# A change to a kernel

A Trainium2 kernel in raw Bass. Each change is traced through the code before it is run; then its result is given, and at the end why.

## The inputs

From the reference program:

~~~python
kernel_name = 'mk_xattn_seq_d2_seqx_r4_7123b8'
~~~

The reference program's inputs, by name, type and shape:

~~~text
x: float32 [8, 112, 512]
ctx_2048: float32 [8, 375, 512]
mask_Bx1xSxS2_ff0: float32 [8, 1, 112, 375]
L0_xattn_Wq: float32 [512, 512]
L0_xattn_bq: float32 [512]
L0_xattn_Wk: float32 [512, 128]
L0_xattn_bk: float32 [128]
L0_xattn_Wv: float32 [512, 128]
L0_xattn_bv: float32 [128]
L0_xattn_Wo: float32 [512, 512]
L0_xattn_bo: float32 [512]
L0_xattn_gamma: float32 [512]
L0_xattn_beta: float32 [512]
L1_xattn_ln1_scale: float32 [512]
L1_xattn_ln1_offset: float32 [512]
L1_xattn_wq1: float32 [512, 2048]
L1_xattn_bq1: float32 [2048]
L1_xattn_wk1: float32 [512, 2048]
L1_xattn_bk1: float32 [2048]
L1_xattn_wv1: float32 [512, 2048]
L1_xattn_bv1: float32 [2048]
L1_xattn_wo1: float32 [2048, 512]
L1_xattn_bo1: float32 [512]
L1_xattn_bias_k1: float32 [1, 1, 16, 128]
L1_xattn_bias_v1: float32 [1, 1, 16, 128]
L1_xattn_ln2_scale: float32 [512]
L1_xattn_ln2_offset: float32 [512]
L1_xattn_wq2: float32 [512, 2048]
L1_xattn_bq2: float32 [2048]
L1_xattn_wk2: float32 [512, 2048]
L1_xattn_bk2: float32 [2048]
L1_xattn_wv2: float32 [512, 2048]
L1_xattn_bv2: float32 [2048]
L1_xattn_wo2: float32 [2048, 512]
L1_xattn_bo2: float32 [512]
L1_xattn_bias_k2: float32 [1, 1, 16, 128]
L1_xattn_bias_v2: float32 [1, 1, 16, 128]
L1_xattn_ln_mlp_scale: float32 [512]
L1_xattn_ln_mlp_offset: float32 [512]
L1_xattn_w_fc1: float32 [512, 2048]
L1_xattn_b_fc1: float32 [2048]
L1_xattn_w_fc2: float32 [2048, 512]
L1_xattn_b_fc2: float32 [512]
~~~

## The kernel

This version passes the check below. Parts that the changes do not touch are left out, as marked.

~~~python
from contextlib import ExitStack
import concourse.bass as bass
from concourse import mybir
F32 = mybir.dt.float32
F32R = mybir.dt.float32r
ALU = mybir.AluOpType
ACT = mybir.ActivationFunctionType
AX_X = mybir.AxisListType.X
P = 128
B, L, S, D = 8, 112, 375, 512
HALVES = 2
HB = B // HALVES
T = HB * L
DC = D // P
SC = 3
KC = S // SC
SK = S + 1
NH0, HD0 = 32, 16
C0 = 4
HPC = NH0 // C0
KV2 = 2
ATT = 2
NH1, HD1 = 16, 128
G1 = 4
HPG = NH1 // G1
# ... lines 26 to 30 left out
PJ, SCR, TP = 3, 2, 2
PJ_C = HB * SC
PJ_CU = 15
PJ_W0 = PJ_C + C0 * PJ_CU
PJ_A = PJ_W0 + 6
PJ_GU = HPG + HB * (HPG + SC) + HB
PJ_AU = 6 + G1 * PJ_GU
PJ_M = PJ_A + ATT * PJ_AU
# ... lines 39 to 45 stand in the diff
MID_M = MID_A + ATT * MID_AU
MID_H = MID_M + HB + MLPG * HPG
K_UNIT = (1, 10, 11, 12)
PLACED = 2
SC_CU, SC_GU = HB * HPC, HB * HPG
SC_A = C0 * SC_CU
SC_H = SC_A + ATT * G1 * SC_GU
TP_CU = HB * HPC + HB
TP_A = C0 * TP_CU
TP_H = TP_A + ATT * G1 * SC_GU
O_A = C0 * HB
O_H = O_A + ATT * G1 * HB
WQ_H = C0 + ATT * G1 + MLPG
WK_H = C0 + ATT * G1
# ... lines 60 to 63 left out
RAW_W0 = RAW_C + 2 * C0
# ... lines 65 to 68 left out
assert PJ_H % PJ == 0 and PJ_A % PJ == 0 and PJ_GU % PJ == 0 and PJ_MU % PJ == 0
assert RAW_C % 2 == 0 and RAW_W0 % 2 == 0
PRM_LN = ATT * G1 * 16
PRM_B1 = PRM_LN + 3 * 8
# ... lines 73 to 82 stand in the diff
    bv_lo_dram = nc.dram_tensor("bv_lo_scratch", (ATT * G1, GW), F32, kind="Internal").ap()
    with ExitStack() as ctx:
        def sb(name, shape, dt=F32):
            return ctx.enter_context(nc.sbuf_tensor(name, shape, dt))
        def sem(name):
            return ctx.enter_context(nc.semaphore(name))
        ctx_hi = sb("ctx_hi", [P, DC, HB, SK], F32R)
        ctx_lo = sb("ctx_lo", [P, DC, HB, SK], F32R)
        h_hi = sb("h_hi", [P, DC, T], F32R)
        h_lo = sb("h_lo", [P, DC, T], F32R)
        qo_hi = sb("qo_hi", [P, 2 * HPG, T], F32R)
        qo_lo = sb("qo_lo", [P, 2 * HPG, T], F32R)
        k_hi = sb("k_hi", [P, HPG, SK], F32R)
        k_lo = sb("k_lo", [P, HPG, SK], F32R)
        v_hi = sb("v_hi", [P, SC * GW], F32R)
        v_lo = sb("v_lo", [P, SC * GW], F32R)
        probs = sb("probs", [P, HPG, 384])
        pt_hi = sb("pt_hi", [P, HPG, SC * L], F32R)
        pt_lo = sb("pt_lo", [P, HPG, SC * L], F32R)
# ... lines 102 to 106 left out
        o_nat = sb("o_nat", [P, HPC, HD0])
        prm = sb("prm", [P, PRM_N])
        cur = sb("cur", [P, 16])
        ln_cur = sb("ln_cur", [P, 8])
        neg_max = sb("neg_max", [P, HPC])
        row_sum = sb("row_sum", [P, 2, HPC])
        inv_sum = sb("inv_sum", [P, HPC])
# ... lines 114 to 118 left out
        probs_flat = probs[:].rearrange("p h n -> p (h n)")
        tmp = [probs_flat[:, 512 * i:512 * i + 512] for i in range(3)]
        xa = xacc[:].rearrange("p (b n) -> p b n", b=HB)
        mask_v = xacc[0:L, 0:HB * S].rearrange("p (b n) -> p b n", b=HB)
        q0_f32 = xacc[:, 1536:1536 + T]
# ... lines 124 to 129 stand in the diff
            "p (n k e) -> p n k e", k=KV2, e=2 * HD0)
        wv_flat = [w["v"][:].rearrange("p c n -> p (c n)") for w in (w_hi, w_lo)]
        ot0 = [w[:, 0:C0 * T].rearrange("p (c t) -> p c t", c=C0) for w in wv_flat]
        flat = {n: [w[n][:].rearrange("p c n -> p (c n)") for w in (w_hi, w_lo)] for n in "qkvo"}
        pj = [ctx.enter_context(nc.psum_tensor(f"pj{i}", [P, 512], F32)) for i in range(PJ)]
# ... lines 135 to 140 stand in the diff
        o_ready, o_mid, o_free = sem("o_ready"), sem("o_mid"), sem("o_free")
        max_ready, exp_ready = sem("max_ready"), sem("exp_ready")
        inv_ready, norm_ready = sem("inv_ready"), sem("norm_ready")
        raw_ready = [sem("raw_ready0"), sem("raw_ready1")]
# ... lines 145 to 150 left out
        q0_ready, v0c_ready, kbias_hi = sem("q0_ready"), sem("v0c_ready"), sem("kbias_hi")
        o_sum, o_inv, o_nat_ready = sem("o_sum"), sem("o_inv"), sem("o_nat_ready")
# ... lines 153 to 163 left out
        def _(sp):
# ... lines 165 to 167 left out
            def load(half_use, n, src, shape):
                slot = n % 2
                dst = raw[:, slot, 0:shape[0] * shape[1]]
                if shape[0] > 1:
                    dst = dst.rearrange("p (c n) -> p c n", c=shape[0])
# ... lines 173 to 277 left out
        def _(pe):
# ... lines 279 to 283 left out
            def transpose(dst, src, parts):
                return nc.tensor.transpose(dst, src, ident[0:parts, 0:parts])
            def q_stage(base, use, unit, width=GW):
                for h in range(width // P):
                    pe.wait_ge(pj_free, base + unit + h + 1)
                    for c in range(DC):
# ... lines 290 to 293 left out
                        last = three(pj[(unit + h) % PJ][:, 0:T], lhs,
                                     (h_hi[:, c, :], h_lo[:, c, :]), c == 0, c == DC - 1)
                    last.then_inc(pj_ready, 1)
            def out_stage(base, use, unit, src, ready, pad=1):
                for b in range(HB):
                    ready(b)
                    pe.wait_ge(pj_free, base + unit + b + 1)
                    for h in range(HPG):
                        if b == 0:
                            pe.wait_ge(w_ready["o"], use * DC + h + 1)
                        last = three(pj[(unit + b) % PJ][0:L, :],
# ... lines 305 to 307 left out
            def ln_stage(base, unit, nl):
                for b in range(HB):
                    pe.wait_ge(xn_ready, nl * HB + b + 1)
                    pe.wait_ge(pj_free, base + unit + b + 1)
                    for c in range(DC):
                        last = transpose(pj[(unit + b) % PJ][:, c * L:(c + 1) * L],
                                         tmp[0][0:L, c * P:(c + 1) * P], L)
                    last.then_inc(pj_ready, 3 if b == HB - 1 else 1)
            pe.wait_ge(setup_dve, 1)
            with pe.Fori(0, HALVES) as hf:
                pjb = hf * PJ_H
                for b in range(HB):
                    pe.wait_ge(ctx_ready, hf * (HB * DC) + (b + 1) * DC)
                    for s in range(SC):
                        unit = b * SC + s
                        pe.wait_ge(pj_free, pjb + unit + 1)
                        if unit == 0:
                            pe.wait_ge(w_ready["v"], hf * WV_H * DC + DC)
                        for c in range(DC):
                            last = three(pj[unit % PJ][0:KC, 0:P],
                                         [t[:, c, b, s * KC:(s + 1) * KC] for t in (ctx_hi, ctx_lo)],
                                         [f[:, c * P:(c + 1) * P] for f in flat["v"]],
                                         c == 0, c == DC - 1)
                        last.then_inc(pj_ready, 1)
                pe.wait_ge(tok_ready, hf * DC + DC)
                pe.sem_inc(pe_passed, 1)
                with pe.Fori(0, C0) as c8:
                    cpj = pjb + c8 * PJ_CU + PJ_C
                    csc = hf * SC_H + c8 * SC_CU
# ... lines 337 to 351 stand in the diff
                            if j == 0:
                                pe.wait_ge(pj_free, cpj + 1 + PJ)
                            pe.wait_ge(pj_free, cpj + unit + 1)
                            for e in range(2):
# ... lines 356 to 413 stand in the diff
                        pe.wait_ge(tp_free, hf * TP_H + TP_A + TP)
                out_stage(pjb + PJ_W0, hf * WO_H, 0, ot0, ready0, pad=3)
                with pe.Fori(0, ATT) as a:
                    apj = pjb + a * PJ_AU + PJ_A
                    ln_stage(apj, 0, hf * NL + a)
                    pe.wait_ge(pj_free, apj + 6 + PJ)
                    pe.sem_inc(pe_passed, 1)
                    with pe.Fori(0, G1) as g:
                        ag = a * G1 + g
                        gpj = apj + g * PJ_GU + 6
                        gsc = hf * SC_H + ag * SC_GU + SC_A
                        gtp = hf * TP_H + ag * SC_GU + TP_A
                        go = hf * O_H + ag * HB + O_A
                        use_k, use_v = hf * WK_H + ag + C0, hf * WV_H + ag + 1
                        def keys1(b, h):
                            unit = HPG + b * (HPG + SC) + h
                            pe.wait_ge(pj_free, gpj + unit + 1)
                            for c in range(DC):
                                if b == 0 and h == 0:
                                    pe.wait_ge(w_ready["k"], use_k * DC + c + 1)
                                last = three(pj[unit % PJ][:, 0:SK],
# ... lines 435 to 438 left out
                        def values1(b, s):
                            unit = HPG + b * (HPG + SC) + HPG + s
                            pe.wait_ge(pj_free, gpj + unit + 1)
                            for c in range(DC):
                                if b == 0 and s == 0:
                                    pe.wait_ge(w_ready["v"], use_v * DC + c + 1)
                                last = three(pj[unit % PJ][0:KC, :],
# ... lines 446 to 448 left out
                            last.then_inc(pj_ready, 1)
                        def scores1(b, h):
                            n = b * HPG + h
                            if h == 0:
                                pe.wait_ge(pj_free, gpj + HPG + b * (HPG + SC) + HPG + PJ)
                            pe.wait_ge(exp_ready, gsc + n + 1)
                            three(scores[n % SCR][0:L, 0:SK],
                                  [q[:, h, b * L:(b + 1) * L] for q in (qo_hi, qo_lo)],
                                  (k_hi[:, h, :], k_lo[:, h, :]), True, True).then_inc(sc_ready, 1)
                        def transpose1(b, h):
                            n = b * HPG + h
                            pe.wait_ge(norm_ready, (hf * ATT * G1 + ag) * SC_GU + n + 1)
                            pe.wait_ge(tp_free, gtp + n + 1)
                            for s in range(SC):
                                last = transpose(tp[n % TP][0:KC + 1, s * L:(s + 1) * L],
                                                 probs[0:L, h, s * KC:(s + 1) * KC + 1], L)
                            last.then_inc(tp_ready, 1)
                        def weigh1(b):
                            if b == 0:
                                pe.wait_ge(bvrow_in, (hf * ATT * G1 + ag) * 32 + 32)
                            pe.wait_ge(pj_free, gpj + HPG + (b + 1) * (HPG + SC) + PJ)
                            pe.wait_ge(o_free, go + b + 1)
                            for h in range(HPG):
                                pe.wait_ge(tp_free, gtp + b * HPG + h + 1 + TP)
                                for s in range(SC):
                                    n = KC + 1 if s == SC - 1 else KC
                                    last = three(o_ps[:, h * L:(h + 1) * L],
                                                 [v[0:n, s, h * P:(h + 1) * P] for v in v1],
                                                 [q[0:n, h, s * L:(s + 1) * L] for q in (pt_hi, pt_lo)],
                                                 s == 0, s == SC - 1)
                            last.then_inc(o_ready, 1)
                        q_stage(gpj, hf * WQ_H + ag + C0, 0)
# ... lines 481 to 497 left out
                            scores1(b, 3)
                            values1(b, 2)
                        for h in range(HPG):
                            transpose1(HB - 1, h)
                        weigh1(HB - 1)
                        def ready1(b):
                            pe.wait_ge(o_free, go + b + 1 + 1)
                        out_stage(gpj, hf * WO_H + ag + 1, PJ_GU - HB,
                                  [q[:, HPG:2 * HPG, :] for q in (qo_hi, qo_lo)], ready1)
                ln_stage(pjb + PJ_M, 0, hf * NL + ATT)
                pe.wait_ge(pj_free, pjb + PJ_M + 6 + PJ)
                pe.sem_inc(pe_passed, 1)
                with pe.Fori(0, MLPG) as m:
                    mpj = pjb + m * PJ_MU + (PJ_M + 6)
                    q_stage(mpj, hf * WQ_H + m + (C0 + ATT * G1), 0)
                    def ready2(b):
                        if b == 0:
                            pe.wait_ge(pj_free, mpj + HPG + PJ)
                    out_stage(mpj, hf * WO_H + m + (1 + ATT * G1), HPG,
                              [q[:, 0:HPG, :] for q in (qo_hi, qo_lo)], ready2, pad=2)
        @block.scalar
        def _(act):
            def move(dst, src, ready, n, bias=None, mid=None):
                act.wait_ge(ready, n)
                if bias is None:
                    i = nc.scalar.activation(dst, src, ACT.Copy)
                else:
                    i = nc.scalar.activation(dst, src, ACT.Identity, bias=bias)
                if mid is not None:
                    i.then_inc(mid, 1)
            def ln_std(nn, which):
                act.wait_ge(ln_chain, nn * 9 + 8)
                nc.scalar.activation(std[0:L, :], mean_var[0:L, :, 1], ACT.Sqrt,
                                     bias=eps[0:L, which:which + 1]).then_inc(std_ready, 1)
            def ln_stage(nl):
                for b in range(HB):
                    act.wait_ge(ln_t, (nl * HB + b + 1) * 4)
                    nc.scalar.activation(h_hi[:, :, b * L:(b + 1) * L],
                                         tmp[1][:, 0:T].rearrange("p (c l) -> p c l", c=DC),
                                         ACT.Copy).then_inc(pj_mid, 1)
            act.wait_ge(setup_bv, 3)
            act.dma_start(bv_hi_dram, pt_hi[:].rearrange("p h n -> p (h n)")[0:8, 0:GW].bitcast(F32)).then_inc(setup_dma, 16)
            act.dma_start(bv_lo_dram, pt_lo[:].rearrange("p h n -> p (h n)")[0:8, 0:GW].bitcast(F32)).then_inc(setup_dma, 16)
            act.wait_ge(setup_dma, 80)
            act.sem_inc(out_done, 16)
            act.wait_ge(setup_pool, 2)
            for s in w_free.values():
                act.sem_inc(s, 1)
            with act.Fori(0, HALVES) as hf:
                pjb = hf * PJ_H
                act.wait_ge(out_done, hf * 16 + 16)
                act.dma_start(mask_v, mask[bass.ds(hf * HB, HB), :, :].rearrange("b p n -> p b n")).then_inc(mask_in, 16)
                for b in range(HB):
                    for s in range(SC):
                        unit = b * SC + s
                        move(v0[0][0:KC, unit, :], pj[unit % PJ][0:KC, 0:P], pj_ready, pjb + unit + 1,
                             mid=pj_mid)
                with act.Fori(0, C0) as c8:
                    cpj = pjb + c8 * PJ_CU + PJ_C
                    csc = hf * SC_H + c8 * SC_CU
                    ctp = hf * TP_H + c8 * TP_CU
# ... lines 559 to 568 stand in the diff
                        nc.scalar.activation(probs[0:L, h, 0:S], probs[0:L, h, 0:S], ACT.Exp,
                                             bias=neg_max[0:L, j:j + 1], scale=-1.0,
# ... lines 571 to 606 stand in the diff
                act.dma_start(probs_flat[0:L, :], rows_in[0:1, 0:3 * D].partition_broadcast(L)).then_inc(rows_ready, 16)
                ln_std(hf * 4, 0)
                with act.Fori(0, ATT) as a:
                    apj = pjb + a * PJ_AU + PJ_A
                    act.wait_ge(post_ln, hf * 12 + 12)
                    act.dma_start(tmp[2][0:L, :], rows_in[0:1, bass.ds((a + 3) * D, D)].partition_broadcast(L)).then_inc(rows_ready, 16)
                    ln_std(hf * 4 + a + 1, 1)
                    ln_stage(hf * NL + a)
                    with act.Fori(0, G1) as g:
                        ag = a * G1 + g
                        gpj = apj + g * PJ_GU + 6
                        gsc = hf * SC_H + ag * SC_GU + SC_A
                        gtp = hf * TP_H + ag * SC_GU + TP_A
                        go = hf * O_H + ag * HB + O_A
                        gg = hf * ATT * G1 + ag
                        def values1(b, s):
                            unit = HPG + b * (HPG + SC) + HPG + s
                            move(v1[0][0:KC, s, :], pj[unit % PJ][0:KC, :], pj_ready, gpj + unit + 1,
                                 mid=pj_mid)
                            if b == HB - 1 and s == SC - 1:
                                act.sem_inc(w_free["v"], 1)
                        def keys1(b, h):
                            unit = HPG + b * (HPG + SC) + h
                            move(k_hi[:, h, 0:S], pj[unit % PJ][:, 0:S], pj_ready, gpj + unit + 1,
                                 bias=cur[:, 4 + h:5 + h], mid=pj_mid)
                            if b == HB - 1 and h == HPG - 1:
                                act.sem_inc(w_free["k"], 1)
                        def exps1(b, h):
                            n = b * HPG + h
                            act.wait_ge(max_ready, gsc + n + 1 + SCR)
                            nc.scalar.activation(probs[0:L, h, 0:SK], scores[n % SCR][0:L, 0:SK], ACT.Exp,
                                                 bias=neg_max[0:L, h:h + 1],
# ... lines 639 to 643 left out
                        def out1(b):
                            act.wait_ge(o_ready, go + b + 1)
                            for h in range(HPG):
                                i = nc.scalar.activation(qo_hi[:, HPG + h, b * L:(b + 1) * L],
                                                         o_ps[:, h * L:(h + 1) * L], ACT.Identity,
                                                         bias=cur[:, 12 + h:13 + h])
# ... lines 650 to 698 left out
        def _(dve):
            def lo_of(dst, src, hi, mid, n, signal, k=1, bias=None):
                dve.wait_ge(mid, n)
                if bias is None:
                    i = nc.vector.tensor_tensor(dst, src, hi.bitcast(F32), ALU.subtract)
                else:
                    i = nc.vector.scalar_tensor_tensor(dst, src, bias, hi.bitcast(F32), ALU.add, ALU.subtract)
                i.then_inc(signal, k)
# ... lines 707 to 716 left out
            def ln_stage(base, unit, nn, nl, mid0, par):
# ... lines 718 to 727 left out
                for b in range(HB):
# ... lines 729 to 731 left out
                    for c in range(DC):
                        nc.vector.tensor_scalar(tmp[1][:, c * L:(c + 1) * L], bank[:, c * L:(c + 1) * L],
                                                ln_cur[:, c:c + 1], ln_cur[:, 4 + c:5 + c],
                                                ALU.mult, ALU.add).then_inc(ln_t, 1)
                    if b + 1 < HB:
                        normed(b + 1)
                    lo_of(h_lo[:, :, b * L:(b + 1) * L], tmp[1][:, 0:T].rearrange("p (c l) -> p c l", c=DC),
                          h_hi[:, :, b * L:(b + 1) * L], pj_mid, mid0 + b + 1, pj_free,
                          3 if b == HB - 1 else 1)
            def out_stage(base, unit, pad=1):
                for b in range(HB):
                    dve.wait_ge(pj_ready, base + unit + b + 1)
                    if b == HB - 1:
                        dve.sem_inc(w_free["o"], 1)
                    nc.vector.tensor_tensor(xa[0:L, b, :], pj[(unit + b) % PJ][0:L, :], xa[0:L, b, :],
                                            ALU.add).then_inc(pj_free, pad if b == HB - 1 else 1)
            def q_stage(base, mid0, done0):
                for h in range(HPG):
                    dve.wait_ge(pj_mid, mid0 + h + 1)
                    nc.vector.tensor_copy(qo_hi[:, h, :], tmp[h % 3][:, 0:T]).then_inc(qh_done, 1)
                    lo_of(qo_lo[:, h, :], tmp[h % 3][:, 0:T], qo_hi[:, h, :], qh_done, done0 + h + 1, pj_free)
            dve.wait_ge(setup_pool, 2)
            dve.sem_inc(pj_free, PJ)
            dve.sem_inc(max_ready, SCR)
            dve.sem_inc(exp_ready, SCR)
            dve.sem_inc(tp_free, TP)
            dve.sem_inc(o_free, 1)
            dve.wait_ge(setup_dma, 48)
            q1 = prm[:, 0:PRM_LN].rearrange("p (j e) -> p j e", e=16)[:, :, 0:HPG]
            nc.vector.tensor_scalar(q1, q1, SCALE1, None, ALU.mult).then_inc(setup_dve, 1)
            q0 = prm[:, PRM_C:PRM_N].rearrange("p (c e) -> p c e", e=3)[:, :, 0]
            nc.vector.tensor_scalar(q0, q0, SCALE0, None, ALU.mult).then_inc(setup_dve, 1)
            rows8 = xa[0:ATT * G1, :, :]
            nc.vector.tensor_tensor(rows8[:, 2, :], rows8[:, 0, :], rows8[:, 1, :], ALU.subtract).then_inc(setup_bv, 1)
            dve.wait_ge(setup_bv, 1)
            row_hi = pt_hi[:].rearrange("p h n -> p (h n)")[0:8, 0:GW]
            row_lo = pt_lo[:].rearrange("p h n -> p (h n)")[0:8, 0:GW]
            nc.vector.tensor_copy(row_hi, rows8[:, 2, :]).then_inc(setup_bv, 1)
            dve.wait_ge(setup_bv, 2)
            nc.vector.tensor_tensor(row_lo, rows8[:, 2, :], row_hi.bitcast(F32), ALU.subtract).then_inc(setup_bv, 1)
            dve.wait_ge(setup_dve, 2)
            with dve.Fori(0, HALVES) as hf:
                pjb = hf * PJ_H
                midb = hf * MID_H
                dve.wait_ge(pj_free, pjb + PJ)
                nc.vector.memset(place_sel.bitcast(F32), 0.0).then_inc(sel_zero, 1)
                dve.wait_ge(sel_zero, hf + 1)
                for kv in range(KV2):
                    heads = ident[:, kv * 64:kv * 64 + 64].rearrange("p (j d) -> p j d", d=HD0)
                    for e in range(2):
                        for r in range(2):
                            at = 64 * kv + 32 * r + 16 * e
                            nc.vector.tensor_copy(place_sel[:, e, 4 * kv:4 * kv + 4, at:at + HD0], heads)
                for b in range(HB):
                    for s in range(SC):
                        unit = b * SC + s
                        lo_of(v0[1][0:KC, unit, :], pj[unit % PJ][0:KC, 0:P], v0[0][0:KC, unit, :],
                              pj_mid, midb + unit + 1, pj_free)
                with dve.Fori(0, C0) as c8:
                    cpj = pjb + c8 * PJ_CU + PJ_C
                    cmid = midb + c8 * MID_CU + MID_C
                    csc = hf * SC_H + c8 * SC_CU
                    ctp = hf * TP_H + c8 * TP_CU
                    co = hf * O_H + c8 * HB
# ... lines 796 to 820 stand in the diff
                        lo_of(dst[1], tp[n % TP][:, 0:L], dst[0], tp_mid, ctp + n + 1, tp_free,
                              bias=cur[:, 2:3])
                    dve.wait_ge(pj_ready, cpj + 1)
                    dve.wait_ge(pj_free, cpj + PJ)
                    dve.wait_ge(tp_free, ctp + TP)
                    nc.vector.tensor_copy(cur[:, 0:3], prm[:, bass.ds(c8 * 3 + PRM_C, 3)]).then_inc(cur_ready, 1)
                    dve.wait_ge(q0_ready, cc + 1)
                    nc.vector.tensor_copy(q0_split[0], q0_f32).then_inc(q0_hi, 1)
# ... lines 829 to 867 stand in the diff
                for b in range(HB):
                    nc.vector.tensor_tensor(xa[0:L, b, :], xa[0:L, b, :], tmp[0][0:L, :], ALU.add).then_inc(bias_added, 1)
                dve.wait_ge(bias_added, hf * 16 + 4)
                out_stage(pjb + PJ_W0, 0, pad=3)
                dve.sem_inc(w_free["v"], 1)
                dve.wait_ge(pj_free, pjb + PJ_A + PJ)
                ln_stats(hf * 4)
                for b in range(HB):
                    nc.vector.tensor_scalar(xa[0:L, b, :], xa[0:L, b, :], mean_var[0:L, b, 0:1],
                                            rstd[0:L, b:b + 1], ALU.subtract, ALU.mult).then_inc(post_ln, 1)
                for k, op in ((1, ALU.mult), (2, ALU.add)):
# ... lines 879 to 882 left out
                dve.sem_inc(dve_passed, 1)
                with dve.Fori(0, ATT) as a:
                    apj = pjb + a * PJ_AU + PJ_A
                    amid = midb + a * MID_AU + MID_A
                    dve.wait_ge(pj_free, apj + PJ)
                    ln_stage(apj, 0, hf * 4 + a + 1, hf * NL + a, amid,
                             prm[:, bass.ds(a * 8 + PRM_LN, 8)])
                    with dve.Fori(0, G1) as g:
                        ag = a * G1 + g
# ... lines 892 to 895 left out
                        go = hf * O_H + ag * HB + O_A
# ... lines 897 to 901 left out
                        def values1(b, s):
                            unit = HPG + b * (HPG + SC) + HPG + s
                            lo_of(v1[1][0:KC, s, :], pj[unit % PJ][0:KC, :], v1[0][0:KC, s, :], pj_mid,
                                  gmid + unit + 1, pj_free)
                        def max1(b, h):
                            n = b * HPG + h
                            dve.wait_ge(sc_ready, gsc + n + 1)
                            nc.vector.tensor_reduce(neg_max[0:L, h:h + 1], scores[n % SCR][0:L, 0:SK], AX_X,
                                                    ALU.max, negate=True).then_inc(max_ready, 1)
                        def norm1(b, h):
                            n = b * HPG + h
                            dve.wait_ge(exp_ready, gsc + n + 1 + SCR)
                            nc.vector.reciprocal(inv_sum[0:L, h:h + 1], row_sum[0:L, 0, h:h + 1]).then_inc(inv_ready, 1)
                            dve.wait_ge(inv_ready, gg + n + 1)
                            nc.vector.tensor_scalar(probs[0:L, h, 0:SK], probs[0:L, h, 0:SK],
                                                    inv_sum[0:L, h:h + 1], None, ALU.mult).then_inc(norm_ready, 1)
                        def split_p(b, h):
                            n = b * HPG + h
# ... lines 920 to 926 stand in the diff
                                    qo_lo[:, HPG + h, cols], o_ps[:, h * L:(h + 1) * L], cur[:, 12 + h:13 + h],
                                    qo_hi[:, HPG + h, cols].bitcast(F32), ALU.add, ALU.subtract)
                            i.then_inc(o_free, 1)
                        dve.wait_ge(pj_ready, gpj + 1)
                        dve.wait_ge(o_free, go + 1)
                        nc.vector.tensor_copy(cur[:], prm[:, bass.ds(ag * 16, 16)]).then_inc(cur_ready, 1)
                        dve.wait_ge(cur_ready, hf * WQ_H + ag + C0 + 1)
                        kb = cur[:, 8:12].unsqueeze(2)
                        nc.vector.tensor_copy(k_hi[:, :, S:SK], kb).then_inc(kbias_hi, 1)
                        dve.wait_ge(kbias_hi, hf * ATT * G1 + ag + 1)
                        nc.vector.tensor_tensor(k_lo[:, :, S:SK], kb, k_hi[:, :, S:SK].bitcast(F32), ALU.subtract)
                        q_stage(gpj, gmid, (hf * (ATT * G1 + MLPG) + ag) * HPG)
# ... lines 939 to 964 left out
                        out_stage(gpj, PJ_GU - HB)
                mlp = pjb + PJ_M
                dve.wait_ge(pj_free, mlp + PJ)
                ln_stage(mlp, 0, hf * 4 + 3, hf * NL + ATT, midb + MID_M, prm[:, PRM_LN + 16:PRM_LN + 24])
                with dve.Fori(0, MLPG) as m:
                    mpj = pjb + m * PJ_MU + (PJ_M + 6)
                    dve.wait_ge(pj_ready, mpj + 1)
                    dve.wait_ge(o_free, hf * O_H + O_H + 1)
                    nc.vector.tensor_copy(cur[:, 0:HPG], prm[:, bass.ds(m * HPG + PRM_B1, HPG)]).then_inc(cur_ready, 1)
                    q_stage(mpj, midb + m * HPG + (MID_M + HB), (hf * (ATT * G1 + MLPG) + m + ATT * G1) * HPG)
                    out_stage(mpj, HPG, pad=2)
def kernel(**inputs):
    import numpy as np
    import concourse.bacc as bacc
    from concourse.bass_utils import run_bass_kernel_spmd
# ... lines 980 to 982 left out
    def columns(v, n):
        return v.reshape(n, P).T
    def both(name):
        return np.stack([i[f"{L1}{name}1"], i[f"{L1}{name}2"]])
    def rep_kv(a):
        s = a.shape[:-1]
        return np.repeat(a.reshape(*s, 8, 1, HD0), 4, axis=-2).reshape(*s, D)
# ... lines 990 to 996 left out
    rows = np.concatenate([i[L0 + "bo"], i[L0 + "gamma"], i[L0 + "beta"], i[L1 + "bo1"], i[L1 + "bo2"],
# ... lines 998 to 1017 left out
~~~

## The check

Each version is built for the chip and then run in the instruction-level simulator with its race detector on. The run must end, and the outputs must be finite and agree with the reference within bounds. A version can fail by a data race, a semaphore race, a deadlock, NaN or inf, wrong values, a read of memory that it has not written, or a refusal by the build. The simulator fills memory that was never written with NaN and refuses most reads of bytes that still belong to an earlier tile.

## Change 1, to the kernel above

~~~diff
--- before.py
+++ after.py
@@ -39,7 +39,7 @@
 PJ_MU = 9
 PJ_H = PJ_M + 6 + MLPG * PJ_MU
 MID_C = HB * SC
-MID_CU = HB
+MID_CU = HB + HPC // 2
 MID_A = MID_C + C0 * MID_CU
 MID_GU = HPG + HB * (HPG + SC)
 MID_AU = HB + G1 * MID_GU
@@ -73,10 +73,12 @@
 PRM_C = PRM_B1 + 16
 PRM_N = PRM_C + C0 * 3
 NL = ATT + 1
-def tp_unit(u, h):
-    return 4 * u + h + max(0, (u - 1) // 2)
+def tp_unit(n):
+    return n + max(0, (n - 5) // HPC)
 def tp_out_unit(b):
-    return 4 * (2 * b + 3) + b if b < HB - 1 else TP_CU - 1
+    return HPC * b + 13 + b if b < HB - 1 else TP_CU - 1
+def mid_keys(b):
+    return 0 if b == 0 else HPC // 2 + b
 def xattn_program(nc, x, x_t, ctx_t, mask, wq0, wk0, wv0, wo0, wq, wk, wv, wo, w1, w2,
                   bias_v, bv, prm_in, rows_in, out):
     bv_hi_dram = nc.dram_tensor("bv_hi_scratch", (ATT * G1, GW), F32, kind="Internal").ap()
@@ -124,6 +126,7 @@
         q0_split = [qo_lo[:, e, :] for e in range(2)]
         place_sel = qo_lo[:].rearrange("p h n -> p (h n)")[:, 2 * T:2 * T + 2 * HPC * P].rearrange(
             "p (e j m) -> p e j m", e=2, j=HPC)
+        k0 = [k_hi[:, 0, :], k_lo[:, 0, :]]
         v0 = [v[:].rearrange("p (n d) -> p n d", d=P) for v in (v_hi, v_lo)]
         v1 = [v[:].rearrange("p (c n) -> p c n", c=SC) for v in (v_hi, v_lo)]
         v0c = k_hi[:].rearrange("p h n -> p (h n)")[:, SK:SK + 768].rearrange(
@@ -135,6 +138,7 @@
         scores = [ctx.enter_context(nc.psum_tensor(f"scores{i}", [P, 512], F32)) for i in range(SCR)]
         tp = [ctx.enter_context(nc.psum_tensor(f"tp{i}", [P, 512], F32)) for i in range(TP)]
         o_ps = ctx.enter_context(nc.psum_tensor("o_ps", [P, 512], F32))
+        o0 = o_ps[0:L, 0:32 * HPC].rearrange("p (h e d) -> p h d e", e=2, d=HD0)
         pj_ready, pj_mid, pj_free = sem("pj_ready"), sem("pj_mid"), sem("pj_free")
         sc_ready = sem("sc_ready")
         tp_ready, tp_mid, tp_free = sem("tp_ready"), sem("tp_mid"), sem("tp_free")
@@ -337,15 +341,17 @@
                     ctp = hf * TP_H + c8 * TP_CU
                     co = hf * O_H + c8 * HB
                     q_stage(cpj, hf * WQ_H + c8, 0, width=P)
-                    def keys0(b):
-                        pe.wait_ge(pj_free, cpj + K_UNIT[b] + 1)
+                    def keys0(b, chunks):
+                        if chunks[0] == 0:
+                            pe.wait_ge(pj_free, cpj + K_UNIT[b] + 1)
                         if b == 0:
                             pe.wait_ge(w_ready["k"], (hf * WK_H + c8) * DC + DC)
-                        for c in range(DC):
+                        for c in chunks:
                             last = three(pj[K_UNIT[b] % PJ][:, 0:SK],
                                          [f[:, c * P:(c + 1) * P] for f in flat["k"]],
                                          (ctx_hi[:, c, b, :], ctx_lo[:, c, b, :]), c == 0, c == DC - 1)
-                        last.then_inc(pj_ready, 3 if b == HB - 1 else 1)
+                        if chunks[-1] == DC - 1:
+                            last.then_inc(pj_ready, 3 if b == HB - 1 else 1)
                     def place(js):
                         for j in js:
                             unit = PLACED + j
@@ -356,58 +362,65 @@
                                 last = nc.tensor.matmul(pj[unit % PJ][:, 0:T], place_sel[:, e, j, :],
                                                         q0_split[e], start=(e == 0), stop=(e == 1))
                             last.then_inc(pj_ready, 1)
-                    def scores0(u, h):
-                        b, j = u // 2, (u % 2) * 4 + h
-                        if u % 2 == 0 and h == 0:
+                    def scores0(n):
+                        b, j = n // HPC, n % HPC
+                        if j == 0:
                             pe.wait_ge(pj_free, cpj + K_UNIT[b] + 1 + PJ)
                         if b == 0:
                             pe.wait_ge(pj_free, cpj + PLACED + j + 1 + PJ)
-                        pe.wait_ge(max_ready, csc + 4 * u + h + 1)
-                        nc.tensor.matmul(scores[h % SCR][0:L, 0:SK], qo_hi[:, j, b * L:(b + 1) * L],
-                                         k_hi[:, 0, :], start=True, stop=True).then_inc(sc_ready, 1)
+                        pe.wait_ge(max_ready, csc + n + 1)
+                        nc.tensor.matmul(scores[n % SCR][0:L, 0:SK], qo_hi[:, j, b * L:(b + 1) * L],
+                                         k0[b % 2], start=True, stop=True).then_inc(sc_ready, 1)
+                    def transpose0(n):
+                        unit = tp_unit(n)
+                        pe.wait_ge(exp_ready, csc + n + 1 + SCR)
+                        pe.wait_ge(tp_free, ctp + unit + 1)
+                        for s in range(SC):
+                            last = transpose(tp[unit % TP][0:KC, s * L:(s + 1) * L],
+                                             probs[0:L, n % 4, s * KC:(s + 1) * KC], L)
+                        last.then_inc(tp_ready, 1)
+                    def weigh0(n):
+                        b, j = n // HPC, n % HPC
+                        at = 32 * j
+                        if n == 0:
+                            pe.wait_ge(v0c_ready, (hf * C0 + c8) * 2 + 2)
+                        if j == 0:
+                            pe.wait_ge(o_free, co + b + 1)
+                        pe.wait_ge(tp_free, ctp + tp_unit(n) + 1 + TP)
+                        for s in range(SC):
+                            keys, v = slice(s * L, (s + 1) * L), v0c[0:KC, b * SC + s, j // 4, :]
+                            nc.tensor.matmul(o_ps[0:L, at:at + 32], pt_hi[0:KC, n % 4, keys], v,
+                                             start=(s == 0), stop=False)
+                            last = nc.tensor.matmul(o_ps[0:L, at:at + HD0], pt_lo[0:KC, n % 4, keys],
+                                                    v[:, 0:HD0], start=False, stop=(s == SC - 1))
+                        if j == HPC - 1:
+                            last.then_inc(o_ready, 1)
                     def out_transpose0(b):
                         n = tp_out_unit(b)
                         pe.wait_ge(o_nat_ready, (hf * C0 + c8) * HB + b + 1)
                         pe.wait_ge(tp_free, ctp + n + 1)
                         transpose(tp[n % TP][:, 0:L],
                                   o_nat[0:L, :, :].rearrange("p h d -> p (h d)"), L).then_inc(tp_ready, 1)
-                    keys0(0)
+                    keys0(0, range(DC))
                     place(range(4))
-                    for h in range(4):
-                        scores0(0, h)
-                    place(range(4, 8))
-                    for u in range(2 * HB):
-                        b, hh = u // 2, u % 2
-                        for h in range(4):
-                            n = tp_unit(u, h)
-                            pe.wait_ge(exp_ready, csc + 4 * u + h + 1 + SCR)
-                            pe.wait_ge(tp_free, ctp + n + 1)
-                            for s in range(SC):
-                                last = transpose(tp[n % TP][0:KC, s * L:(s + 1) * L],
-                                                 probs[0:L, h, s * KC:(s + 1) * KC], L)
-                            last.then_inc(tp_ready, 1)
-                            if u + 1 < 2 * HB:
-                                scores0(u + 1, h)
-                        if u % 2 == 0 and u + 2 < 2 * HB:
-                            keys0((u + 2) // 2)
-                        if u % 2 == 0 and u >= 2:
-                            out_transpose0(u // 2 - 1)
-                        if u == 0:
-                            pe.wait_ge(v0c_ready, (hf * C0 + c8) * 2 + 2)
-                        if hh == 0:
-                            pe.wait_ge(o_free, co + b + 1)
-                        for h in range(4):
-                            j = hh * 4 + h
-                            pe.wait_ge(tp_free, ctp + tp_unit(u, h) + 1 + TP)
-                            for s in range(SC):
-                                keys = slice(s * L, (s + 1) * L)
-                                nc.tensor.matmul(o_ps[0:L, 32 * j:32 * j + 32], pt_hi[0:KC, h, keys],
-                                                 v0c[0:KC, b * SC + s, hh, :], start=(s == 0), stop=False)
-                                last = nc.tensor.matmul(o_ps[0:L, 32 * j:32 * j + HD0], pt_lo[0:KC, h, keys],
-                                                        v0c[0:KC, b * SC + s, hh, 0:HD0], start=False,
-                                                        stop=(s == SC - 1))
-                        if hh == 1:
-                            last.then_inc(o_ready, 1)
+                    for n in range(4):
+                        scores0(n)
+                        place([4 + n])
+                    for n in range(SC_CU):
+                        b, j = n // HPC, n % HPC
+                        transpose0(n)
+                        if n + 4 < SC_CU:
+                            scores0(n + 4)
+                        if j < 2 and b + 1 < HB:
+                            keys0(b + 1, (2 * j, 2 * j + 1))
+                        if n >= 2 and (j != 2 or b == 0):
+                            if j == 3 and b > 0:
+                                weigh0(n - 3)
+                            weigh0(n - 2)
+                        if n >= 12 and j == 4:
+                            out_transpose0((n - 12) // HPC)
+                    weigh0(SC_CU - 2)
+                    weigh0(SC_CU - 1)
                     out_transpose0(HB - 1)
                 def ready0(b):
                     if b == 0:
@@ -559,10 +572,13 @@
                     co = hf * O_H + c8 * HB
                     cc = hf * C0 + c8
                     def keys0(b):
-                        move(k_hi[:, 0, :], pj[K_UNIT[b] % PJ][:, 0:SK], pj_ready, cpj + K_UNIT[b] + 1,
+                        move(k0[b % 2], pj[K_UNIT[b] % PJ][:, 0:SK], pj_ready, cpj + K_UNIT[b] + 1,
                              bias=cur[:, 1:2], mid=pj_mid)
                         if b == HB - 1:
                             act.sem_inc(w_free["k"], 1)
+                    def placed(j):
+                        unit = PLACED + j
+                        move(qo_hi[:, j, :], pj[unit % PJ][:, 0:T], pj_ready, cpj + unit + 1, mid=pj_mid)
                     def exps0(n):
                         b, j, h = n // HPC, n % HPC, n % 4
                         act.wait_ge(max_ready, csc + n + 1 + SCR)
@@ -571,36 +587,33 @@
                                              accum_out=row_sum[0:L, b % 2, j:j + 1]).then_inc(exp_ready, 1)
                     def out0(b):
                         n = tp_out_unit(b)
-                        for k, dst in ((0, ot0[0]),):
-                            act.wait_ge(tp_ready, ctp + n + 1)
-                            nc.scalar.activation(dst[:, bass.ds(c8, 1), b * L:(b + 1) * L].rearrange("p c l -> p (c l)"),
-                                                 tp[n % TP][:, 0:L], ACT.Identity,
-                                                 bias=cur[:, 2:3]).then_inc(tp_mid, 1)
+                        act.wait_ge(tp_ready, ctp + n + 1)
+                        nc.scalar.activation(
+                            ot0[0][:, bass.ds(c8, 1), b * L:(b + 1) * L].rearrange("p c l -> p (c l)"),
+                            tp[n % TP][:, 0:L], ACT.Identity, bias=cur[:, 2:3]).then_inc(tp_mid, 1)
                     act.wait_ge(cur_ready, hf * WQ_H + c8 + 1)
                     act.wait_ge(pj_ready, cpj + 1)
                     act.sem_inc(w_free["q"], 1)
                     nc.scalar.activation(q0_f32, pj[0][:, 0:T], ACT.Identity, bias=cur[:, 0:1],
                                          scale=SCALE0).then_inc(q0_ready, 1)
                     keys0(0)
-                    for n in range(3):
-                        exps0(n)
-                    for u in range(2 * HB):
-                        for h in range(4):
-                            n = tp_unit(u, h)
-                            move(pt_hi[0:KC, h, :], tp[n % TP][0:KC, 0:SC * L], tp_ready, ctp + n + 1,
-                                 mid=tp_mid)
-                            if 4 * u + h + 3 < SC_CU:
-                                exps0(4 * u + h + 3)
-                        if u % 2 == 0 and u + 2 < 2 * HB:
-                            keys0((u + 2) // 2)
-                        if u % 2 == 0 and u >= 2:
-                            out0(u // 2 - 1)
-                        if u % 2 == 1:
-                            b = u // 2
-                            act.wait_ge(o_ready, co + b + 1)
-                            nc.scalar.activation(o_nat[0:L, :, :],
-                                                 o_ps[0:L, 0:256].rearrange("p (h e) -> p h e", e=32)[:, :, HD0:32],
-                                                 ACT.Copy).then_inc(o_mid, 1)
+                    placed(1)
+                    placed(3)
+                    exps0(0)
+                    placed(5)
+                    exps0(1)
+                    placed(7)
+                    exps0(2)
+                    for n in range(SC_CU):
+                        b, j, unit = n // HPC, n % HPC, tp_unit(n)
+                        move(pt_hi[0:KC, n % 4, :], tp[unit % TP][0:KC, 0:SC * L], tp_ready, ctp + unit + 1,
+                             mid=tp_mid)
+                        if n + 3 < SC_CU:
+                            exps0(n + 3)
+                        if j == 1 and b + 1 < HB:
+                            keys0(b + 1)
+                        if n >= 12 and j == 4:
+                            out0((n - 12) // HPC)
                     out0(HB - 1)
                 act.wait_ge(max_ready, hf * SC_H + SC_A + SCR)
                 act.dma_start(xa[0:L, :, :], x[bass.ds(hf * T, T), :].rearrange("(b p) n -> p b n", p=L)).then_inc(x_in, 16)
@@ -796,25 +809,40 @@
                     cc = hf * C0 + c8
                     ob = hf * (C0 * HB) + c8 * HB
                     def keys0(b):
-                        dve.wait_ge(pj_mid, cmid + b + 1)
+                        dve.wait_ge(pj_mid, cmid + mid_keys(b) + 1)
                         for r in (32, 96):
                             rows = slice(r, r + 32)
                             i = nc.vector.scalar_tensor_tensor(
-                                k_hi[rows, 0, :], pj[K_UNIT[b] % PJ][rows, 0:SK], cur[rows, 1:2],
-                                k_hi[rows, 0, :].bitcast(F32), ALU.add, ALU.subtract)
+                                k0[b % 2][rows, :], pj[K_UNIT[b] % PJ][rows, 0:SK], cur[rows, 1:2],
+                                k0[b % 2][rows, :].bitcast(F32), ALU.add, ALU.subtract)
                         i.then_inc(pj_free, 3 if b == HB - 1 else 1)
-                    def placed(js):
-                        for j in js:
-                            unit = PLACED + j
+                    def placed(j):
+                        unit = PLACED + j
+                        if j % 2 == 1:
+                            dve.wait_ge(pj_mid, cmid + 1 + j // 2 + 1)
+                            dve.wait_ge(pj_free, cpj + unit + PJ)
+                            dve.sem_inc(pj_free, 1)
+                        else:
                             dve.wait_ge(pj_ready, cpj + unit + 1)
                             nc.vector.tensor_copy(qo_hi[:, j, :], pj[unit % PJ][:, 0:T]).then_inc(pj_free, 1)
-                    def max0(u, h):
-                        b, j = u // 2, (u % 2) * 4 + h
-                        dve.wait_ge(sc_ready, csc + 4 * u + h + 1)
+                    def max0(n):
+                        b, j = n // HPC, n % HPC
+                        dve.wait_ge(sc_ready, csc + n + 1)
                         dve.sem_inc(dve_passed, 1)
                         nc.vector.tensor_tensor_reduce(
-                            probs[0:L, h, 0:S], scores[h % SCR][0:L, 0:S], mask_v[:, b, :], -1.0, 3.0e38,
+                            probs[0:L, n % 4, 0:S], scores[n % SCR][0:L, 0:S], mask_v[:, b, :], -1.0, 3.0e38,
                             ALU.add, ALU.min, neg_max[0:L, j:j + 1]).then_inc(max_ready, 1)
+                    def sum_outputs(b):
+                        dve.wait_ge(o_ready, co + b + 1)
+                        nc.vector.tensor_reduce(o_nat[0:L], o0, AX_X, ALU.add).then_inc(o_free, 1)
+                    def scale_outputs(b):
+                        dve.wait_ge(exp_ready, csc + HPC * (b + 1) + SCR)
+                        nc.vector.reciprocal(inv_sum[0:L, :], row_sum[0:L, b % 2, :]).then_inc(o_inv, 1)
+                        dve.wait_ge(o_inv, ob + b + 1)
+                        dve.wait_ge(o_free, co + b + 2)
+                        nc.vector.tensor_tensor(o_nat[0:L], o_nat[0:L],
+                                                inv_sum[0:L, :].unsqueeze(2).broadcast_to([L, HPC, HD0]),
+                                                ALU.mult).then_inc(o_nat_ready, 1)
                     def out0(b):
                         n = tp_out_unit(b)
                         dst = [o[:, bass.ds(c8, 1), b * L:(b + 1) * L].rearrange("p c l -> p (c l)") for o in ot0]
@@ -829,39 +857,33 @@
                     lo_of(q0_split[1], q0_f32, q0_split[0], q0_hi, cc + 1, pj_free)
                     dve.wait_ge(cur_ready, hf * WQ_H + c8 + 1)
                     keys0(0)
-                    placed(range(4))
+                    for j in range(4):
+                        placed(j)
                     dve.wait_ge(mask_in, hf * 16 + 16)
-                    for h in range(4):
-                        max0(0, h)
-                    placed(range(4, 8))
+                    for n in range(4):
+                        max0(n)
+                        placed(4 + n)
                     for e, v in enumerate(v0):
                         nc.vector.tensor_copy(
                             v0c[0:KC, :, :, e * HD0:(e + 1) * HD0],
                             v[0:KC, :, bass.ds(c8 * (KV2 * HD0), KV2 * HD0)].bitcast(F32).rearrange(
                                 "p n (k d) -> p n k d", d=HD0)).then_inc(v0c_ready, 1)
-                    for u in range(2 * HB):
-                        b = u // 2
-                        for h in range(4):
-                            n = tp_unit(u, h)
-                            if u + 1 < 2 * HB:
-                                max0(u + 1, h)
-                            lo_of(pt_lo[0:KC, h, :], tp[n % TP][0:KC, 0:SC * L], pt_hi[0:KC, h, :],
-                                  tp_mid, ctp + n + 1, tp_free)
-                        if u % 2 == 0 and u + 2 < 2 * HB:
-                            keys0((u + 2) // 2)
-                        if u % 2 == 0 and u >= 2:
-                            out0(u // 2 - 1)
-                        if u % 2 == 1:
-                            dve.wait_ge(exp_ready, csc + 4 * u + 4 + SCR)
-                            nc.vector.reciprocal(inv_sum[0:L, :], row_sum[0:L, b % 2, :]).then_inc(o_inv, 1)
-                            dve.wait_ge(o_mid, co + b + 1)
-                            o_hi = o_ps[0:L, 0:256].rearrange("p (h e) -> p h e", e=32)[:, :, 0:HD0]
-                            nc.vector.tensor_tensor(o_nat[0:L], o_hi, o_nat[0:L], ALU.add).then_inc(o_free, 1)
-                            dve.wait_ge(o_inv, ob + b + 1)
-                            dve.wait_ge(o_free, co + b + 2)
-                            nc.vector.tensor_tensor(o_nat[0:L], o_nat[0:L],
-                                                    inv_sum[0:L, :].unsqueeze(2).broadcast_to([L, HPC, HD0]),
-                                                    ALU.mult).then_inc(o_nat_ready, 1)
+                    for n in range(SC_CU):
+                        b, j, unit = n // HPC, n % HPC, tp_unit(n)
+                        if n >= 10 and j == 2:
+                            sum_outputs((n - 10) // HPC)
+                        if n + 4 < SC_CU:
+                            max0(n + 4)
+                        lo_of(pt_lo[0:KC, n % 4, :], tp[unit % TP][0:KC, 0:SC * L], pt_hi[0:KC, n % 4, :],
+                              tp_mid, ctp + unit + 1, tp_free)
+                        if j == 1 and b + 1 < HB:
+                            keys0(b + 1)
+                        if n >= 10 and j == 2:
+                            scale_outputs((n - 10) // HPC)
+                        if n >= 12 and j == 4:
+                            out0((n - 12) // HPC)
+                    sum_outputs(HB - 1)
+                    scale_outputs(HB - 1)
                     out0(HB - 1)
                 dve.wait_ge(x_in, hf * 16 + 16)
                 dve.wait_ge(rows_ready, hf * 64 + 16)
@@ -920,7 +942,7 @@
                             lo_of(pt_lo[0:KC + 1, h, :], tp[n % TP][0:KC + 1, 0:SC * L],
                                   pt_hi[0:KC + 1, h, :], tp_mid, gtp + n + 1, tp_free)
                         def out1(b):
-                            dve.wait_ge(o_mid, go + b + 1)
+                            dve.wait_ge(o_mid, (hf * ATT * G1 + ag) * HB + b + 1)
                             for h in range(HPG):
                                 cols = slice(b * L, (b + 1) * L)
                                 i = nc.vector.scalar_tensor_tensor(
~~~

### Trace

1. Hunks in order.
- `MID_CU` becomes `HB + HPC // 2` = 4 + 4 = 8: the `pj_mid` count per `c8`.
- `tp_unit(n)` and `tp_out_unit` are renumbered; `mid_keys` is new.
- `k0` double-buffers the keys in `k_hi[:, 0, :]` and `k_lo[:, 0, :]`.
- `o0` is a view `[L, 8, 16, 2]` of `o_ps`.
- PE: `keys0` in chunks, a per-head loop over `n` with `transpose0` and `weigh0`; touches `pj`, `scores`, `tp`, `o_ps`.
- ACT: `keys0` into `k0[b % 2]`, odd `placed`, the `o_nat` copy and its `o_mid` increment removed.
- DVE: `keys0`, `placed`, `max0`, `sum_outputs`, `scale_outputs`; `o_free`, `o_inv`, `o_nat_ready`.
- DVE `out1`: the `o_mid` wait is renumbered.

2. Transpose numbering, `TP_CU` = 36. `tp_unit`: n = 0..12 gives 0..12, n = 13..20 gives 14..21, n = 21..28 gives 23..30, n = 29..31 gives 32..34. `tp_out_unit`: 13, 22, 31, 35. The out-transposes are issued after n = 12, 20, 28 and at the end on PE, ACT and DVE. Do 0..35 appear once each and in issue order? They do.

3. `pj_mid` on ACT per `c8`: `keys0(0)` gives 1, `placed(1,3,5,7)` give 2..5, `keys0(1..3)` give 6, 7, 8. DVE waits `cmid + mid_keys(b) + 1` = 1, 6, 7, 8 and `cmid + 1 + j // 2 + 1` = 2, 3, 4, 5. The total 8 equals `MID_CU`.

4. `pj_free` with the new `dve.sem_inc`. After unit u is freed the value is `cpj + u + 1 + PJ`. For odd j, DVE waits `cpj + unit + PJ`, which is unit − 1 freed by the copy's own completion, and ACT's `pj_mid`. Can the sequencer increment overtake the copy before it? The wait on `pj_free` stops that. The DVE order of frees is 0, 1, 2..9, 10, 11, 12 (+3) = 15 = `PJ_CU`. PE `pj_ready` keeps the same order: `keys0(1)` ends at n = 1, `keys0(2)` at n = 9, `keys0(3)` at n = 17. Banks `pj[1]`, `pj[2]`, `pj[0]` for units 10, 11, 12 take no other matmul between the two chunks, so each accumulation group stays whole.

5. Progress of the prologue. PE: `scores0(0)` needs units 1 and 2 freed, then `place([4])` (unit 6) needs `pj_free >= cpj + 7`, unit 3 freed. `scores0(2)` needs `max_ready >= csc + 3`, that is `max0(0)`, which DVE issues after `placed(0..3)`. `scores0(3)` needs `max0(1)`, after `placed(4)`, whose `place` PE issued earlier. DVE `placed(5)` needs ACT `placed(5)`, behind `exps0(0)`, which needs only `max0(0)`. ACT `placed(7)` needs `place([7])`, behind `scores0(3)`, available. `scores0(4)` needs unit 6 freed and `max0(2)`. No cycle forms here.

6. Progress in the loop. At n = 1 PE issues `transpose0(1)`, `scores0(5)`, then ends `keys0(1)`; ACT moves it after `exps0(4)`, DVE frees unit 10 at its n = 1. `scores0(8)` at n = 4 waits `cpj + 10 + 1 + PJ` = 14, met. `weigh0` order: 0 at n = 2, up to 7 at n = 9, none at n = 10, then 8 and 9 at n = 11; likewise at 18/19 and 26/27; 29 at n = 31, then 30, 31. All 32 run once. `weigh0(8)` waits `o_free >= co + 2`, given by `sum_outputs(0)` at DVE n = 10, which needs `weigh0(7)` only.

7. Reuse of `pt_hi[n % 4]` with the delayed `weigh0(8)`. ACT overwrites slot 0 at n = 12 after `tp_ready` of `transpose0(12)`, which PE issues after `weigh0(8)` at n = 11. The Trainium skill, "TensorE: Matmul & The Clock Gate", states that matmuls complete in program order, so the read has ended. `pt_lo` follows through `tp_mid`.

8. Reuse of `probs[n % 4]` and `neg_max`. `max0(n + 4)` waits `sc_ready` of `scores0(n + 4)`, issued after `transpose0(n)`, which waited `exp_ready` for `exps0(n)`. That also orders `neg_max[j]` against `exps0(n − 4)`. Bank `scores[n % 2]` is rewritten after `max_ready >= csc + n + 1`, `max0(n − 2)` done.

9. `k0` buffers. ACT `keys0(b + 1)` writes after `pj_ready` from PE at n = 8b + 1; the previous readers of that buffer are the scores of batch b − 1, last issued at n = 8b − 5. For the next `c8`, `keys0(0)` follows all PE work. `v0c` starts at column `SK` of `k_hi`, clear of head 0. Is every byte of `k_lo[:, 0, :]` written before `scores0(8)`? ACT writes all 128 partitions × `SK`. Against attention 1's use of `k_lo` in the previous half, the `pj_ready` chain through PE orders the write. Both tensors are `F32R`, so the operand types are unchanged.

10. `row_sum[b % 2]`. `scale_outputs(0)` at n = 10 waits `exp_ready >= csc + 8 + SCR`. The next writer of slot 0, `exps0(16)`, waits `max0(16)`, issued at DVE n = 12. Before that, the DVE-internal `dve.wait_ge(o_inv, ob + b + 1)` holds DVE until the reciprocal has finished.

11. `o_nat` has a new writer, `sum_outputs(b)`. Readers: `out_transpose0(b − 1)` at PE n = 8b + 4. `o_ready` for b comes from `weigh0(8b + 7)` at PE n = 8b + 9, later in PE order. For b = 3, `out_transpose0(2)` at n = 28 precedes `weigh0(31)`. For b = 0 of the next `c8`, DVE `out0(3)` has waited `tp_mid`. The scale waits `o_free >= co + b + 2`, the reduce's completion. `inv_sum` is rewritten behind `o_ready` for b, which PE gives after `out_transpose0(b − 1)` waited `o_nat_ready`.

12. Values of `o0`. Column `32h + 16e + d`: e = 0 holds hi·hi + lo·hi, e = 1 holds hi·lo. After `p h d e` the innermost axis is e, so `AX_X` adds the two halves into `[L, 8, 16]`, the shape of `o_nat[0:L]`. One PSUM input, three free dims, fp32 output in SBUF: legal by the printed lines. All 256 columns are written by `weigh0` before `o_ready`. In `weigh0`, each `start=(s == 0)` clears the bank's bits, but each head's group ends before the next begins; the Trainium skill, "PSUM — Partial Sum Buffer", says only bits are cleared, so finished heads keep their data. `j // 4` equals the old `hh`.

13. `o_ps` bank: DVE reads between `o_ready` and `o_free`; PE writes only after `o_free >= co + b + 1`. ACT no longer reads it in this phase. `o_free` still gains `HB` per `c8`.

14. `o_mid` now counts attention 1 only: `(hf * ATT * G1 + ag) * HB + b + 1`, 32 per half. ACT's increment lies in left-out lines 650 on; any other wait on `o_mid` would also be there.

15. Removed orderings. The ACT write of `qo_hi[:, j]` follows `place`, behind all earlier PE readers. `q0_hi`, `v0c_ready` and `mask_in` waits remain. `max0` still raises `dve_passed` 32 times per `c8`.

16. Weighing. No fault follows from the printed lines. The riskiest new access is the `sem_inc(pj_free, 1)` in DVE `placed`, closed by `dve.wait_ge(pj_free, cpj + unit + PJ)`; next is the `k_lo` key buffer, closed by `pj_ready` in PE order. A semaphore race is the residual possibility. The forecast is a pass.

Verdict before the run: it passes the check (chance of passing: 80 in 100).

### Result

The version passed the check.

## Why change 1 passed

A near version failed with a data race:

~~~text
PsumBankConflict: PSUM bank conflict (core 0): Activation READ(o_ps) and the earlier PE WRITE(o_ps) both use PSUM bank 7, partitions 0-31, and nothing orders them: the earlier instruction is PE instruction #320 and engine Activation is only synchronized with PE instructions through #303.
Prior Instruction I-1906 :  PE Matmult out=[dt.float32@o_ps_set+288:[[512, 112], [1, 16]]] in=[dt.float32r@k_hi_set+696:[[1504, 125], [1, 16]], dt.float32r@pt_lo_set+560:[[1344, 125], [1, 112]]] start_tensor_calc=False stop_tensor_calc=True tile_size=(128, 128) tile_position=(0, 0) 
[cut]
~~~

From that version to this one (the hunks that bear on the fault; 7 others are left out):

~~~diff
--- before.py
+++ after.py
@@ -139,5 +139,5 @@
         tp = [ctx.enter_context(nc.psum_tensor(f"tp{i}", [P, 512], F32)) for i in range(TP)]
         o_ps = ctx.enter_context(nc.psum_tensor("o_ps", [P, 512], F32))
-        o0 = [o_ps[0:L, 256 * i:256 * i + 256].rearrange("p (h e) -> p h e", e=32) for i in range(2)]
+        o0 = o_ps[0:L, 0:32 * HPC].rearrange("p (h e d) -> p h d e", e=2, d=HD0)
         pj_ready, pj_mid, pj_free = sem("pj_ready"), sem("pj_mid"), sem("pj_free")
         sc_ready = sem("sc_ready")
@@ -382,5 +382,5 @@
                     def weigh0(n):
                         b, j = n // HPC, n % HPC
-                        at = 256 * (b % 2) + 32 * j
+                        at = 32 * j
                         if n == 0:
                             pe.wait_ge(v0c_ready, (hf * C0 + c8) * 2 + 2)
@@ -414,5 +414,7 @@
                         if j < 2 and b + 1 < HB:
                             keys0(b + 1, (2 * j, 2 * j + 1))
-                        if n >= 2:
+                        if n >= 2 and (j != 2 or b == 0):
+                            if j == 3 and b > 0:
+                                weigh0(n - 3)
                             weigh0(n - 2)
                         if n >= 12 and j == 4:
@@ -590,8 +592,4 @@
                             ot0[0][:, bass.ds(c8, 1), b * L:(b + 1) * L].rearrange("p c l -> p (c l)"),
                             tp[n % TP][:, 0:L], ACT.Identity, bias=cur[:, 2:3]).then_inc(tp_mid, 1)
-                    def lo_outputs(b):
-                        act.wait_ge(o_ready, co + b + 1)
-                        nc.scalar.activation(o_nat[0:L, :, :], o0[b % 2][:, :, HD0:32],
-                                             ACT.Copy).then_inc(o_mid, 1)
                     act.wait_ge(cur_ready, hf * WQ_H + c8 + 1)
                     act.wait_ge(pj_ready, cpj + 1)
@@ -611,6 +609,4 @@
                         move(pt_hi[0:KC, n % 4, :], tp[unit % TP][0:KC, 0:SC * L], tp_ready, ctp + unit + 1,
                              mid=tp_mid)
-                        if n >= 10 and j == 2:
-                            lo_outputs((n - 10) // HPC)
                         if n + 3 < SC_CU:
                             exps0(n + 3)
@@ -774,5 +769,5 @@
             dve.sem_inc(exp_ready, SCR)
             dve.sem_inc(tp_free, TP)
-            dve.sem_inc(o_free, 2)
+            dve.sem_inc(o_free, 1)
             dve.wait_ge(setup_dma, 48)
             q1 = prm[:, 0:PRM_LN].rearrange("p (j e) -> p j e", e=16)[:, :, 0:HPG]
@@ -838,12 +833,12 @@
                             probs[0:L, n % 4, 0:S], scores[n % SCR][0:L, 0:S], mask_v[:, b, :], -1.0, 3.0e38,
                             ALU.add, ALU.min, neg_max[0:L, j:j + 1]).then_inc(max_ready, 1)
-                    def outputs(b):
+                    def sum_outputs(b):
+                        dve.wait_ge(o_ready, co + b + 1)
+                        nc.vector.tensor_reduce(o_nat[0:L], o0, AX_X, ALU.add).then_inc(o_free, 1)
+                    def scale_outputs(b):
                         dve.wait_ge(exp_ready, csc + HPC * (b + 1) + SCR)
                         nc.vector.reciprocal(inv_sum[0:L, :], row_sum[0:L, b % 2, :]).then_inc(o_inv, 1)
-                        dve.wait_ge(o_mid, co + b + 1)
-                        nc.vector.tensor_tensor(o_nat[0:L], o0[b % 2][:, :, 0:HD0], o_nat[0:L],
-                                                ALU.add).then_inc(o_free, 1)
                         dve.wait_ge(o_inv, ob + b + 1)
-                        dve.wait_ge(o_free, co + b + 3)
+                        dve.wait_ge(o_free, co + b + 2)
                         nc.vector.tensor_tensor(o_nat[0:L], o_nat[0:L],
                                                 inv_sum[0:L, :].unsqueeze(2).broadcast_to([L, HPC, HD0]),
@@ -876,4 +871,6 @@
                     for n in range(SC_CU):
                         b, j, unit = n // HPC, n % HPC, tp_unit(n)
+                        if n >= 10 and j == 2:
+                            sum_outputs((n - 10) // HPC)
                         if n + 4 < SC_CU:
                             max0(n + 4)
~~~

The weakest place is `o_ps`, one PSUM bank (512 fp32 columns) that PE fills per batch while another engine drains it. The Trainium skill, "PSUM — Partial Sum Buffer", gives the rule: two engines on one bank × quadrant collide even at disjoint columns, so the guard goes by bank.

The near version split the bank by `at = 256 * (b % 2) + 32 * j` and started with `dve.sem_inc(o_free, 2)`, so `weigh0(8)` waited for no reader. The message's PE write fits `weigh0(9)`, s = 2: `o_ps_set+288` is 256 + 32, and `pt_lo_set+560` is 336 + 224. The Activation read is `lo_outputs(0)` at ACT n = 10. Its own wait is `o_ready` from `weigh0(7)`, and the `move` before it waited for `transpose0(10)`. The 17 PE instructions after that one (`scores0(14)`, six of `weigh0(8)`, three of `transpose0(11)`, `scores0(15)`, six of `weigh0(9)`) match the gap from #303 to #320.

Here `o_free` starts at 1, and `pe.wait_ge(o_free, co + b + 1)` in `weigh0` at `j == 0` needs `co + 2` for batch 1. Only the completion of `tensor_reduce(o_nat[0:L], o0, AX_X, ALU.add).then_inc(o_free, 1)` supplies it, and that reduce waits `o_ready` first. That wait line stood in the near version too, where the extra credit emptied it. ACT no longer reads `o_ps` in this phase. Postponing `weigh0(8)` to n = 11 stays safe because `transpose0(12)`, which gates the rewrite of `pt_hi` slot 0, follows it on PE. The chip: not run.

The trace in hindsight. Step 13 decided it: DVE reads `o_ps` between `o_ready` and `o_free`, and PE writes after `o_free >= co + b + 1`; steps 6 and 7 supplied the counts and the slot reuse. Step 16 ranked the `sem_inc(pj_free, 1)` in `placed` as riskiest, whereas the near version broke at the `o_ps` bank. Step 14 rested on left-out lines for ACT's `o_mid` increment, and step 12 took the builder's acceptance of the reordered `o0` view on trust. The result settles both, and the semaphore-race doubt of step 16, for the check only.

To carry over. When a change re-pipelines matmuls into a PSUM tensor that another engine drains, check the free semaphore's starting credit against the wait, so that PE cannot write any column of that bank × quadrant before the reader completes. Column halves of one bank do not make a double buffer.
